# A change to a kernel

A Trainium2 kernel in raw Bass. Each change is traced through the code before it is run; then its result is given, and at the end why.

## The inputs

From the reference program:

~~~python
kernel_name = 'mk_adaln_ffn_d1_seqx_r4_e3c43f'
~~~

The reference program's inputs, by name, type and shape:

~~~text
x: float32 [16, 256, 512]
cond_2048: float32 [16, 512]
L0_cond_W_emb: float32 [512, 1024]
L0_cond_b_emb: float32 [1024]
L0_cond_g_norm: float32 [512]
L0_cond_W_qkv: float32 [512, 1536]
L0_cond_g_q: float32 [32]
L0_cond_g_k: float32 [32]
L0_cond_W_out: float32 [512, 512]
L0_ffn_w_fc: float32 [2048, 512]
L0_ffn_w_proj: float32 [512, 2048]
~~~

## The kernel

This version passes the check below. Parts that the changes do not touch are left out, as marked.

~~~python
from contextlib import ExitStack
import concourse.bass as bass
from concourse import mybir
F32 = mybir.dt.float32
F32R = mybir.dt.float32r
F16 = mybir.dt.float16
BF16 = mybir.dt.bfloat16
ACT = mybir.ActivationFunctionType
ALU = mybir.AluOpType
AX = mybir.AxisListType.X
P = 128
B, N, D = 16, 256, 512
HEADS = 16
DH = D // HEADS
F = 4 * D
TT = N // P
KT = D // P
FT = F // P
HPG = P // DH
GROUPS = HEADS // HPG
QKV_W = 3 * D
EPS = 1e-6
LOGIT_SCALE = DH ** -0.5
UNITS = FT // 2
VW = DH + 1
MROW = 3 * DH
STACK_ROWS = MROW + 1
ROW_COPIES = 4
LO_Q, HI_Q, HI_K, LO_K = range(4)
V_SCALE = 16.0
WO_SCALE = 16.0
XN_SCALE = 16.0
Y_SCALE = V_SCALE * WO_SCALE
PIECES = [(0, 0), (0, 1), (1, 0), (1, 1)]
MAX_AFTER_PART = [(), (0, 1), (2, 3), (4, 5)]
MAX_AFTER_UNIT = [(6, 7), (8, 9), (10, 11), (12, 13), (14, 15), (), (), ()]
MAX_TURN_UNIT = 5
BEHIND = 2
QKV = [[("qkv", n, k) for k in range(KT)] for n in range(4)]
V = [[("v", t, k) for k in range(KT)] for t in range(TT)]
PROJ0, PROJ1 = [[("proj", t, e) for e in range(UNITS)] for t in range(TT)]
EARLY = 2
FILLER = [QKV[1][0:2], QKV[1][2:4], PROJ1[0:2], PROJ1[2:3],
          QKV[2][0:2], QKV[2][2:3], QKV[2][3:4] + PROJ1[3:4], PROJ1[4:5],
          QKV[3][0:2], QKV[3][2:4], PROJ1[5:6], PROJ1[6:7],
          V[0][0:2], V[0][2:3], V[0][3:4] + PROJ1[7:8], PROJ0[0:EARLY]]
END = V[1][0:1] + [HEADS - 2] + V[1][1:2] + [HEADS - 1] + V[1][2:4]
SQUARE_AT = {0: 0, 2: 1, 7: 2, 10: 3}
NORM_AT = {3: 0, 5: 1, 10: 2, 12: 3}
TURN_AT = {4: ("piece", 0), 5: ("stats", 0), 6: ("heads", 0), 7: ("piece", 1), 8: ("rms", 0),
           10: ("heads", 1), 11: ("piece", 2), 13: ("piece", 3), 14: ("heads", 2)}
FOLD_AT, STAT_AT, OUT1_AT, RMS_AT = 2, 8, 15, 3
FC_AT = {0: (0, 1), 6: (2,), 7: (3,)}
ABS_AT = {8: 0, 10: 1, 12: 2, 14: 3}
def place(h):
    return h % HPG * GROUPS + h // HPG
def nth(b, per, k):
    return b * per + k
def tile_no(t):
    return TT - t
def live(b):
    return b is not None and not (isinstance(b, int) and b < 0)
def stages(i):
    if not isinstance(i, int):
        return i - 2, i - 1, i, i + 1, i + 2
    return tuple(b if 0 <= b < B else None for b in range(i - 2, i + 3))
def turn_uses(i):
    _, ffn, att, qkv, pre = stages(i)
    runs = {"y": ffn, "stats": ffn, "max": att, "heads": att, "piece": qkv, "rms": pre}
    uses = [("y", 0), ("y", 1), ("max", 0)] + [TURN_AT[slot] for slot in sorted(TURN_AT)] + [("heads", 3)]
    return [use for use in uses if runs[use[0]] is not None]
FULL = len(turn_uses(1))
def turn_base(i):
    if isinstance(i, int):
        return sum(len(turn_uses(j)) for j in range(-2, i))
    return (i - 1) * FULL + turn_base(1)
def turn(i, use):
    return turn_base(i) + turn_uses(i if isinstance(i, int) else 1).index(use)
def adaln_ffn_kernel(nc, x, xT, condT, w_emb, b_emb, g_norm, g_qk, w_qkv, w_out, w_fcT, w_projT, out):
    with ExitStack() as ctx:
        def sb(name, shape, dt=F32):
            return ctx.enter_context(nc.sbuf_tensor(name, shape, dt))
        def bank(name):
            return ctx.enter_context(nc.psum_tensor(name, [P, 512], F32))
        def sem(name):
            return ctx.enter_context(nc.semaphore(name))
        wq_hi = sb("wq_hi", [P, KT, QKV_W], F32R)
        wq_lo = sb("wq_lo", [P, KT, QKV_W], F32R)
        wo_hi = sb("wo_hi", [P, KT, D], F16)
        wo_lo = sb("wo_lo", [P, KT, D], F16)
# ... lines 91 to 95 left out
        half = sb("half", [P, HEADS])
# ... lines 97 to 101 left out
        mod_a = sb("mod_a", [P, KT, B])
        mod_s = sb("mod_s", [P, KT, B])
        cur_a = sb("cur_a", [P, KT])
        cur_s = sb("cur_s", [P, KT])
# ... lines 106 to 113 left out
        xT_sb = sb("xT_sb", [P, KT, N])
        xtok = sb("xtok", [P, TT, D])
        xres = sb("xres", [P, TT, D])
        junk = sb("junk", [P, D], BF16)
        ssx = sb("ssx", [P, TT])
        msx = sb("msx", [P, TT])
        rx = sb("rx", [P, TT])
        xn_hi = sb("xn_hi", [P, KT, N], F32R)
        xn_lo = sb("xn_lo", [P, KT, N], F32R)
# ... lines 123 to 138 left out
        oT_hi = sb("oT_hi", [P, GROUPS, N], F16)
        oT_lo = sb("oT_lo", [P, GROUPS, N], F16)
        bn = sb("bn", [P, TT, 6])
        mv = sb("mv", [P, TT, 2])
        var1 = sb("var1", [P, TT])
        rs1 = sb("rs1", [P, TT])
        nb1 = sb("nb1", [P, TT])
# ... lines 146 to 170 left out
        PROJ_ORDER = (3, 0, 1, 2)
        QB = [bank("QA"), bank("QB")]
        T = bank("T")
        SB = [bank("SA"), bank("SB")]
        PV = bank("PV")
        FB = [bank("F0"), bank("F1")]
# ... lines 177 to 181 left out
        ld_xT = sem("ld_xT")
        ld_xtok = sem("ld_xtok")
# ... lines 184 to 205 left out
        y_done = sem("y_done")
# ... lines 207 to 212 left out
        vproj_done = sem("vproj_done")
        turned = sem("turned")
        ssx_r = sem("ssx_r")
        xn1_r = sem("xn1_r")
# ... lines 217 to 220 left out
        xhi_r = sem("xhi_r")
# ... lines 222 to 228 left out
        mv_r = sem("mv_r")
        var1_r = sem("var1_r")
        nb1_r = sem("nb1_r")
        vlo_r = sem("vlo_r")
        max_r = sem("max_r")
        hlo_r = sem("hlo_r")
        cur_a_r = sem("cur_a_r")
        cur_s_r = sem("cur_s_r")
        msx_r = sem("msx_r")
        u_r = sem("u_r")
        xlo_r = sem("xlo_r")
# ... lines 240 to 251 left out
        unturned = sem("unturned")
        rs1_r = sem("rs1_r")
        rx_r = sem("rx_r")
# ... lines 255 to 274 left out
        def nothing():
            pass
        C_POOL = 5
        block = ctx.enter_context(nc.Block())
        @block.sync
        def _(sp):
            for dst, src in ((cond_sb[:, :, :], condT.rearrange("(k p) b -> p k b", p=P)),
                             (bemb_sb[:, :], b_emb), (gn_sb[:, :], g_norm), (gqk_sb[:, :], g_qk)):
                sp.dma_start(dst, src).then_inc(ld_const, 16)
            sp.dma_start(emb_raw.rearrange("p (k n) -> p k n", k=KT),
                         w_emb.rearrange("(k p) n -> p k n", p=P)).then_inc(ld_emb, 16)
            def weights():
                for k in range(KT):
                    sp.dma_start(wq_raw[k], w_qkv[k * P:(k + 1) * P, :]).then_inc(ld_wq[k], 16)
                sp.dma_start(wo_raw.rearrange("p (k n) -> p k n", k=KT),
                             w_out.rearrange("(k p) n -> p k n", p=P)).then_inc(ld_wo, 16)
                for k in (2, 3, 0, 1):
                    if k < 2:
                        sp.wait_ge(wq_l, KT)
                    sp.dma_start(ffn_raw[0][k], w_fcT[k * P:(k + 1) * P, :]).then_inc(ld_ffn[k], 16)
            def proj_weights():
                for k in range(4):
                    sp.wait_ge(s_tern, k if k == 3 else min(k + 1, 2))
                    if k == 2:
                        sp.wait_ge(wo_h, 2)
                    sp.dma_start(ffn_raw[1][k].rearrange("p (k n) -> p k n", k=KT),
                                 w_projT[k * KT * P:(k + 1) * KT * P, :].rearrange("(k p) n -> p k n", p=P)
                                 ).then_inc(ld_ffn[k], 16)
            def iteration(i):
                late, ffn, att, qkv, pre = stages(i)
                if pre is not None:
                    if live(pre - 1):
                        sp.wait_ge(ssx_r, nth(pre - 1, TT, TT))
                    sp.dma_start(xtok[:, :, :], x_t[pre]).then_inc(ld_xtok, 16)
                    if live(pre - 1):
                        sp.wait_ge(xlo_r, nth(pre - 1, KT, KT))
                    sp.dma_start(xT_sb[:, :, :], xT[pre]).then_inc(ld_xT, 16)
                if late is not None:
                    sp.wait_ge(out_r, nth(late, TT, TT))
                    sp.dma_start(out_t[late], xres[:, :, :]).then_inc(st_out, 16)
                if ffn is not None:
                    if live(ffn - 1):
                        sp.wait_ge(st_out, nth(ffn - 1, 16, 16))
                    sp.dma_start(xres[:, :, :], x_t[ffn]).then_inc(ld_xres, 16)
                if att is not None:
                    sp.wait_ge(unturned, turn(i, ("max", 0)) + 1)
                    sp.dma_start(stk[MROW:MROW + 1, :, 0, :], mrow[0:HEADS, :]).then_inc(dma_m, 16)
                if isinstance(i, int) and i == 0:
                    proj_weights()
                if qkv is not None:
                    sp.wait_ge(unturned, turn(i, ("piece", 3)) + 1)
                    if att is not None:
                        sp.wait_ge(s_done, nth(att, HEADS, HEADS))
                    else:
                        sp.wait_ge(emb_done, 1)
                    for j in range(HPG):
                        src, dst = slice(DH * j, DH * j + DH), slice(GROUPS * j, GROUPS * j + GROUPS)
                        for w in range(2):
                            sp.dma_start(stk[0:DH, dst, w, :], qkT[src, :, HI_Q + w, :]).then_inc(dma_stk[j], 16)
                        for c, first in ((1, LO_Q), (2, HI_Q)):
                            sp.dma_start(stk[DH * c:DH * c + DH, dst, :, :], qkT[src, :, first:first + 3:2, :]
                                         ).then_inc(dma_stk[j], 16)
# ... lines 337 to 344 left out
            for i in range(B - 2, B + 2):
                iteration(i)
            sp.wait_ge(st_out, nth(B - 1, 16, 16))
        @block.gpsimd
        def _(pool):
            pool.memset(ident[:, :], 0.0).then_inc(c_id, 1)
            pool.wait_ge(c_id, 1)
            pool.affine_select(out=ident[:, :], in_=ident[:, :], compare_op=ALU.not_equal, fill=1.0, base=0,
                               pattern=[[-1, P]], channel_multiplier=1).then_inc(c_pool, 1)
            pool.memset(ones[:, :], 1.0).then_inc(c_pool, 1)
            pool.memset(ones16[:, :], 1.0).then_inc(c_pool, 1)
            pool.memset(half[:, :], -0.5).then_inc(c_pool, 1)
            pool.memset(v_hi[:, :, :, DH:VW], 1.0).then_inc(c_pool, 1)
            pool.wait_ge(c_pool, C_POOL)
            def iteration(i):
                late, ffn, att, qkv, pre = stages(i)
                if ffn is not None:
                    pool.wait_ge(var1_r, nth(ffn, 1, 1))
                    pool.tensor_tensor(rs1[:, :], var1[:, :], half[:, 0:TT], ALU.pow).then_inc(rs1_r, 1)
                if ffn is not None:
                    if live(ffn - 1):
                        pool.wait_ge(fold_r, nth(ffn - 1, 1, 1))
                    for n in range(1, UNITS):
                        for s, (src, ready) in enumerate(((hg, gelu_r), (hq, hsq_r))):
                            pool.wait_ge(ready, nth(ffn, UNITS, n + 1))
                            if n == 1:
                                a = src[:, 0, :]
                            else:
                                pool.wait_ge(sum_r, nth(ffn, 2 * (UNITS - 1), 2 * (n - 2) + s + 1))
                                a = acc[:, s, :]
                            pool.tensor_tensor(acc[:, s, :], a, src[:, n % 2, :], ALU.add).then_inc(sum_r, 1)
                for h in range(HEADS):
                    if h == RMS_AT and pre is not None:
                        pool.wait_ge(msx_r, nth(pre, 1, 1))
                        pool.tensor_tensor(rx[:, :], msx[:, :], half[:, 0:TT], ALU.pow).then_inc(rx_r, 1)
                    if h in SQUARE_AT and qkv is not None:
                        n = SQUARE_AT[h]
                        pool.wait_ge(msq_r, nth(qkv, 4, n + 1))
                        pool.tensor_tensor(rqk[:, n % 2, :], msq[:, n % 2, :], half[:, :], ALU.pow
                                           ).then_inc(rqk_r, 1)
                    if h == STAT_AT - 3 and ffn is not None:
                        pool.wait_ge(var2_r, nth(ffn, 2, 2))
                        pool.tensor_tensor(rs2[:, :], var2[:, :], half[:, 0:TT], ALU.pow).then_inc(rs2_r, 1)
            run(pool, iteration, nothing, nothing, nothing)
        @block.tensor
        def _(pe):
            pe.wait_ge(c_pool, C_POOL)
# ... lines 392 to 399 left out
            def weight_sums(w):
                pe.wait_ge(s_mod, 2 * KT)
                pe.wait_ge(s_abs, 4 * (w + 1))
                pe.matmul(FB[w][:, 0:4], ones[:, :], parts[:, w, :], start=True, stop=True).then_inc(s_tot, 1)
            def column_sums():
                weight_sums(1)
                pe.wait_ge(s_tern, 8)
                for k in range(FT):
                    mm = pe.matmul(FB[0][:, :], ones16[:, :], proj_t[:, k, :], start=(k == 0), stop=(k == FT - 1))
                mm.then_inc(s_cs, 1)
            def split_mm(dst, x_hi, x_lo, w_hi, w_lo, first, last):
                pe.matmul(dst, x_hi, w_hi, start=first, stop=False)
                pe.matmul(dst, x_hi, w_lo, start=False, stop=False)
                return pe.matmul(dst, x_lo, w_hi, start=False, stop=last)
            def qkv_mm(dst, t, n, k):
                return split_mm(dst, xn_hi[:, k, t * P:(t + 1) * P], xn_lo[:, k, t * P:(t + 1) * P],
                                wq_hi[:, k, n * D:(n + 1) * D], wq_lo[:, k, n * D:(n + 1) * D],
                                k == 0, k == KT - 1)
            def iteration(i):
                late, ffn, att, qkv, pre = stages(i)
                def open_turn(use):
                    before = turn(i, use)
                    if not (isinstance(before, int) and before == 0):
                        pe.wait_ge(unturned, before)
                def value_proj(t, k):
                    if k == 0:
                        pe.wait_ge(qkn_r, nth(qkv, 4, 3 + t))
                    mm = qkv_mm(QB[t][:, :], t, 2, k)
                    if k == KT - 1:
                        mm.then_inc(vproj_done, 1)
                def second(b, t, e):
                    if e == 0:
                        pe.wait_ge(gelu_r, nth(b, UNITS, UNITS))
                        pe.wait_ge(hlo_r, nth(b, UNITS, UNITS))
                    for k in range(2 * e, 2 * e + 2):
                        col = (k % 2) * N + t * P
                        pe.matmul(FB[t][:, :], hs[:, 0, k // 2, col:col + P], proj_t[:, k, :],
                                  start=(k == 0), stop=False)
                        mm = pe.matmul(FB[t][:, :], hs[:, 1, k // 2, col:col + P], proj_t[:, k, :],
                                       start=False, stop=(k == FT - 1))
                    if e == UNITS - 1:
                        mm.then_inc(proj_done, 1)
                def y_turn(t):
                    pe.wait_ge(xn1_r, nth(ffn, TT, t + 1))
                    open_turn(("y", t))
                    for k in range(KT):
                        mm = pe.transpose(T[:, k * P:(k + 1) * P], xn1[:, t, k * P:(k + 1) * P], ident[:, :])
                    mm.then_inc(turned, 1)
                def row_max(k):
                    if k % GROUPS == 0:
                        pe.wait_ge(dma_stk[k // GROUPS], nth(att, 16 * ROW_COPIES, 16 * ROW_COPIES))
                    if k < 2:
                        if live(att - 1):
                            pe.wait_ge(phi_r, nth(att - 1, HEADS, HEADS - 1 + k))
                    else:
                        pe.wait_ge(max_r, nth(att, HEADS, k - 1))
                    for t in range(TT):
                        mm = pe.matmul(SB[k % 2][:, t * N:(t + 1) * N], stk[0:MROW, k, 0, t * P:(t + 1) * P],
                                       stk[0:MROW, k, 1, :], start=True, stop=True)
                    mm.then_inc(max_done, 1)
# ... lines 460 to 486 left out
                def heads_turn(g):
                    pe.wait_ge(o_r, nth(att, GROUPS, g + 1))
                    open_turn(("heads", g))
                    for t in range(TT):
                        mm = pe.transpose(T[:, t * P:(t + 1) * P], o_sb[:, g % 2, t, :], ident[:, :])
                    mm.then_inc(turned, 1)
                def between(item):
                    kind, n, c = item
                    if kind == "qkv" and qkv is not None:
                        t, w = PIECES[n]
                        if n == 0 and c == 0:
                            pe.wait_ge(xlo_r, nth(qkv, KT, KT))
                            if isinstance(qkv, int) and qkv == 0:
                                pe.wait_ge(wq_l, KT)
                        if c == 0:
                            if n >= 2:
                                pe.wait_ge(qkn_r, nth(qkv, 4, n - 1))
                            elif ffn is not None:
                                pe.wait_ge(xn1_r, nth(ffn, TT, n + 1))
                            elif live(qkv - 1):
                                pe.wait_ge(vlo_r, nth(qkv - 1, TT, n + 1))
                        mm = qkv_mm(QB[n % 2][:, :], t, w, c)
                        if c == KT - 1:
# ... lines 510 to 514 left out
                    if kind == "v" and qkv is not None:
                        value_proj(n, c)
                if ffn is not None:
                    pe.wait_ge(unturned, turn_base(i) - 1)
                    if isinstance(ffn, int) and ffn == 0:
                        pe.wait_ge(wo_h, 2)
                    for ks in (range(KT - 1), (KT - 1,)):
                        for t in range(TT):
                            if ks[0] == KT - 1 and t == 0:
                                pe.wait_ge(unturned, turn_base(i))
                            if ks[0] == 0:
                                if att is not None:
                                    pe.wait_ge(vlo_r, nth(att, TT, t + 1))
                                else:
                                    pe.wait_ge(xn1_r, nth(ffn - 1, TT, t + 1))
                            for k in ks:
                                mm = split_mm(QB[t][:, :], oT_hi[:, k, t * P:(t + 1) * P],
                                              oT_lo[:, k, t * P:(t + 1) * P],
                                              wo_hi[:, k, :], wo_lo[:, k, :], k == 0, k == KT - 1)
                            if ks[0] == KT - 1:
                                mm.then_inc(y_done, 1)
                for c in range(4):
                    if late is not None:
                        for e in range(max(2 * c, EARLY), 2 * c + 2):
                            second(late, 0, e)
                    if ffn is not None and c >= 2:
                        y_turn(c - 2)
                    if att is not None:
                        for k in MAX_AFTER_PART[c]:
                            row_max(k)
                for n in range(UNITS):
                    if ffn is not None:
                        if n == 0:
                            pe.wait_ge(unturned, turn(i, ("y", 1)) + 1)
                        if n >= 2:
                            pe.wait_ge(gelu_r, nth(ffn, UNITS, n - 1))
# ... lines 551 to 612 left out
        def _(act):
            def qkv_weights():
                for k in range(KT):
                    act.wait_ge(ld_wq[k], 16)
                    act.activation(wq_hi[:, k, :], wq_raw[k], ACT.Identity).then_inc(wq_h, 1)
            def magnitudes(w, k):
                n = 4 * w + ((k + 2) % 4 if w == 0 else k)
                act.wait_ge(ld_ffn[k], 16 * (w + 1))
                if n:
                    act.wait_ge(s_abs, n)
                act.activation(acc[:, :, :].rearrange("p s n -> p (s n)").bitcast(BF16), ffn_raw[w][k], ACT.Abs,
                               accum_out=parts[:, w, k:k + 1]).then_inc(s_abs, 1)
            def weights():
                act.wait_ge(wo_i, KT)
                act.activation(wo_hi[:, :, :].rearrange("p k n -> p (k n)"), wo_raw, ACT.Identity,
                               scale=WO_SCALE).then_inc(wo_h, 1)
                for k in (2, 3, 0, 1):
                    magnitudes(0, k)
            def iteration(i):
                late, ffn, att, qkv, pre = stages(i)
                if qkv is not None:
                    act.wait_ge(cur_s_r, nth(qkv, 1, 1))
                    if live(qkv - 1):
                        act.wait_ge(vproj_done, nth(qkv - 1, TT, TT))
                    act.wait_ge(unturned, turn(i - 1, ("rms", 0)) + 1)
                    for k in range(KT):
                        act.activation(xn_hi[:, k, :], u[:, k, :], ACT.Identity, bias=cur_s[:, k:k + 1]
                                       ).then_inc(xhi_r, 1)
                if ffn is not None:
                    act.wait_ge(nb1_r, nth(ffn, 1, 1))
                    for t in range(TT):
                        act.wait_ge(y_done, nth(ffn, TT, t + 1))
                        act.activation(xn1[:, t, :], QB[t][:, :], ACT.Identity, bias=nb1[:, t:t + 1],
                                       scale=rs1[:, t:t + 1]).then_inc(xn1_r, 1)
                if ffn is not None:
                    for t in range(TT):
                        act.wait_ge(turned, turn(i, ("y", t)) + 1)
                        if live(ffn - 1) and t == 0:
                            act.wait_ge(fc_done, nth(ffn - 1, UNITS, UNITS))
                        act.activation(yT_hi[:, :, t * P:(t + 1) * P], T[:, :].rearrange("p (k n) -> p k n", k=KT),
                                       ACT.Copy).then_inc(yhi_r, 1)
                for n in range(UNITS):
                    if ffn is not None:
                        last = nth(ffn, UNITS, n - 1) if n >= 2 else None
                        act.wait_ge(fc_done, nth(ffn, UNITS, n + 1))
                        if n >= 2:
                            act.wait_ge(hlo_r, last)
                            act.wait_ge(sum_r, nth(ffn, 2 * (UNITS - 1), max(2 * (n - 2), 1)))
# ... lines 661 to 670 left out
                        if n >= 2:
                            act.wait_ge(sum_r, nth(ffn, 2 * (UNITS - 1), 2 * max(n - 2, 1)))
                        act.activation(hq[:, n % 2, :], hg[:, n % 2, :], ACT.Square).then_inc(hsq_r, 1)
                for h in range(HEADS):
                    if isinstance(i, int) and i == 0 and h in ABS_AT:
                        magnitudes(1, ABS_AT[h])
                    if h == RMS_AT and pre is not None:
                        act.wait_ge(ld_xtok, nth(pre, 16, 16))
                        if live(pre - 1):
                            act.wait_ge(msx_r, nth(pre - 1, 1, 1))
                        for t in range(TT):
                            if t or live(pre - 1):
                                act.wait_ge(ssx_r, nth(pre, TT, t) if t else nth(pre - 1, TT, TT))
                            act.activation(junk[:, :], xtok[:, t, :], ACT.Square, accum_out=ssx[:, t:t + 1]
                                           ).then_inc(ssx_r, 1)
                    if att is not None:
                        act.wait_ge(s_done, nth(att, HEADS, h + 1))
                        if h >= 2:
                            act.wait_ge(plo_r, nth(att, HEADS, h - 1))
                        elif live(att - 1):
                            act.wait_ge(plo_r, nth(att - 1, HEADS, HEADS - 1 + h))
# ... lines 692 to 700 left out
                    if h in SQUARE_AT and qkv is not None:
                        n = SQUARE_AT[h]
                        act.wait_ge(qk_done, nth(qkv, 4, n + 1))
                        if n >= 2 or live(qkv - 1):
                            act.wait_ge(ssq_r, nth(qkv, 4, n - 1) if n >= 2 else nth(qkv - 1, 4, 3 + n))
                        act.activation(sq[:, n % 2, :], QB[n % 2][:, :], ACT.Square).then_inc(qsq_r, 1)
                    kind, n = TURN_AT.get(h, (None, 0))
                    if kind == "piece" and qkv is not None:
                        t, w = PIECES[n]
                        act.wait_ge(turned, turn(i, ("piece", n)) + 1)
                        if n == 0 and live(qkv - 1):
                            for j in range(HPG):
                                act.wait_ge(dma_stk[j], nth(qkv - 1, 16 * ROW_COPIES, 16 * ROW_COPIES))
                        act.activation(qkT[:, :, (HI_Q, HI_K)[w], t * P:(t + 1) * P], T[:, :].rearrange("p (k n) -> p k n", k=KT),
                                       ACT.Identity, scale=g_k[:, 0:1] if w else 1.0).then_inc(qkhi_r, 1)
                    if kind == "heads" and att is not None:
                        heads_hi(i, att, n)
# ... lines 718 to 723 left out
            def value_hi(b, t):
                act.wait_ge(vproj_done, nth(b, TT, t + 1))
                if live(b - 1):
                    act.wait_ge(pv_done, nth(b - 1, HEADS, HEADS))
                act.activation(v_hi[:, t, :, 0:DH], QB[t][:, :].rearrange("p (h d) -> p h d", h=HEADS),
                               ACT.Copy, scale=V_SCALE).then_inc(vhi_r, 1)
            def heads_hi(i, att, g):
                act.wait_ge(turned, turn(i, ("heads", g)) + 1)
                if live(att - 1) and g == 0:
                    act.wait_ge(y_done, nth(att - 1, TT, TT))
                act.activation(oT_hi[:, g, :], T[:, 0:N], ACT.Copy).then_inc(ohi_r, 1)
# ... lines 735 to 737 left out
        def _(dve):
# ... lines 739 to 750 left out
            def qkv_weights():
                for k in range(KT):
                    dve.wait_ge(wq_h, k + 1)
                    dve.tensor_tensor(wq_lo[:, k, :], wq_raw[k], wq_hi[:, k, :].bitcast(F32), ALU.subtract
                                      ).then_inc(wq_l, 1)
                dve.wait_ge(emb_done, 1)
                dve.memset(stk[MROW:STACK_ROWS, :, 1, :], 1.0).then_inc(s_ones, 1)
# ... lines 758 to 780 left out
            def first_weights():
                dve.wait_ge(ld_wo, 16)
                for k in range(KT):
                    blk = wo_raw[:, k * D + k * P:k * D + (k + 1) * P]
                    dve.tensor_tensor(blk, blk, ident[:, :], ALU.add).then_inc(wo_i, 1)
                dve.wait_ge(wo_h, 1)
                dve.scalar_tensor_tensor(wo_lo[:, :, :].rearrange("p k n -> p (k n)"), wo_raw, WO_SCALE,
                                         wo_hi[:, :, :].rearrange("p k n -> p (k n)"), ALU.mult, ALU.subtract
                                         ).then_inc(wo_h, 1)
                magnitude(0)
# ... lines 791 to 802 left out
            def value_lo(b, t):
                dve.wait_ge(vhi_r, nth(b, TT, t + 1))
                dve.scalar_tensor_tensor(v_lo[:, t, :, :], QB[t][:, :].rearrange("p (h d) -> p h d", h=HEADS), V_SCALE,
                                         v_hi[:, t, :, 0:DH], ALU.mult, ALU.subtract).then_inc(vlo_r, 1)
            def row_max(att, k):
                dve.wait_ge(max_done, nth(att, HEADS, k + 1))
                dve.tensor_reduce(rowmax[:, :, k:k + 1].rearrange("p t o -> p (t o)"),
                                  SB[k % 2][:, :].rearrange("p (t n) -> p t n", t=TT), AX, ALU.max
                                  ).then_inc(max_r, 1)
            def heads_out(att, g):
                dve.wait_ge(pv_done, nth(att, HEADS, HPG * (g + 1)))
                pv = PV[:, 0:TT * HPG * VW].rearrange("p (t j w) -> p t j w", t=TT, j=HPG)
                if g or live(att - 1):
                    dve.wait_ge(o_r, nth(att, GROUPS, g) if g else nth(att - 1, GROUPS, GROUPS))
                dve.reciprocal(rden[:, :, :], pv[:, :, :, DH]).then_inc(rden_r, 1)
                dve.wait_ge(rden_r, nth(att, GROUPS, g + 1))
                dve.tensor_tensor(o_sb[:, g % 2, :, :].rearrange("p t (j d) -> p t j d", j=HPG), pv[:, :, :, 0:DH],
                                  rden[:, :, :].unsqueeze(3).to_broadcast([P, TT, HPG, DH]), ALU.mult
                                  ).then_inc(o_r, 1)
            def heads_lo(att, g):
                dve.wait_ge(ohi_r, nth(att, GROUPS, g + 1))
                dve.tensor_tensor(oT_lo[:, g, :], T[:, 0:N], oT_hi[:, g, :], ALU.subtract).then_inc(unturned, 1)
            def result(b, t):
                dve.wait_ge(proj_done, nth(b, TT, tile_no(t)))
                if t:
                    dve.wait_ge(c_r, nth(b, 2, 2))
                    dve.wait_ge(ld_xres, nth(b, 16, 16))
                if t == 0 or live(b - 1):
                    dve.wait_ge(out_r, nth(b, TT, 1) if t == 0 else nth(b - 1, TT, TT))
                dve.scalar_tensor_tensor(res[:, :], colsum[:, :], c1[:, t:t + 1], FB[t][:, :],
                                         ALU.mult, ALU.subtract).then_inc(res_r, 1)
                dve.wait_ge(res_r, nth(b, TT, tile_no(t)))
                dve.scalar_tensor_tensor(xres[:, t, :], res[:, :], c2[:, t:t + 1], xres[:, t, :],
                                         ALU.mult, ALU.add).then_inc(out_r, 1)
            def iteration(i):
                late, ffn, att, qkv, pre = stages(i)
                if qkv is not None:
                    if live(qkv - 1):
                        dve.wait_ge(xlo_r, nth(qkv - 1, KT, KT))
                    dve.tensor_copy(cur_s[:, :], mod_s[:, :, bass.ds(qkv, 1)].rearrange("p k o -> p (k o)")
                                    ).then_inc(cur_s_r, 1)
                    dve.wait_ge(cur_s_r, nth(qkv, 1, 1))
                    for k in range(KT):
                        dve.wait_ge(xhi_r, nth(qkv, KT, k + 1))
                        dve.scalar_tensor_tensor(xn_lo[:, k, :], u[:, k, :], cur_s[:, k:k + 1],
                                                 xn_hi[:, k, :].bitcast(F32), ALU.add, ALU.subtract
                                                 ).then_inc(xlo_r, 1)
                if ffn is not None:
                    for t in range(TT):
                        dve.wait_ge(y_done, nth(ffn, TT, t + 1))
                        dve.bn_stats(bn[:, t, :], QB[t][:, :]).then_inc(bn_r, 1)
                    for t in range(TT):
                        dve.wait_ge(c_pool, C_POOL)
                        dve.wait_ge(bn_r, nth(ffn, TT, t + 1))
                        dve.bn_aggr(mv[:, t, :], bn[:, t, :]).then_inc(mv_r, 1)
                    dve.wait_ge(mv_r, nth(ffn, TT, TT))
                    dve.tensor_scalar(var1[:, :], mv[:, :, 1], 1.0 / XN_SCALE ** 2, EPS * (Y_SCALE / XN_SCALE) ** 2,
                                      ALU.mult, ALU.add).then_inc(var1_r, 1)
                if ffn is not None:
                    dve.wait_ge(rs1_r, nth(ffn, 1, 1))
                    dve.scalar_tensor_tensor(nb1[:, :], mv[:, :, 0], -1.0, rs1[:, :], ALU.mult, ALU.mult
                                             ).then_inc(nb1_r, 1)
                for c in range(4):
                    if att is not None:
                        for k in MAX_AFTER_PART[c]:
                            row_max(att, k)
                    if ffn is not None and c >= 2:
                        half_y = slice((c - 2) * P, (c - 1) * P)
                        dve.wait_ge(yhi_r, nth(ffn, TT, c - 1))
                        dve.tensor_tensor(yT_lo[:, :, half_y], T[:, :].rearrange("p (k n) -> p k n", k=KT),
                                          yT_hi[:, :, half_y], ALU.subtract).then_inc(unturned, 1)
                if late is not None:
                    result(late, 0)
                for n in range(UNITS):
                    if isinstance(i, int) and i == 0:
                        for k in FC_AT.get(n, ()):
                            ternary(0, k)
                    if att is not None:
                        for k in MAX_AFTER_UNIT[n]:
                            row_max(att, k)
                    if ffn is not None:
                        dve.wait_ge(hhi_r, nth(ffn, UNITS, n + 1))
                        dve.scalar_tensor_tensor(hs[:, 1, n, :], hg[:, n % 2, :], g_inv[:, 0:1], hs[:, 0, n, :],
                                                 ALU.mult, ALU.subtract).then_inc(hlo_r, 1)
                    if n == MAX_TURN_UNIT and att is not None:
                        dve.wait_ge(turned, turn(i, ("max", 0)) + 1)
                        if live(att - 1):
                            dve.wait_ge(dma_m, nth(att - 1, 16, 16))
                        dve.tensor_scalar(mrow[0:HEADS, :], T[0:HEADS, 0:N], -1.0, None, ALU.mult
                                          ).then_inc(unturned, 1)
                for h in range(HEADS):
                    if att is not None:
                        dve.wait_ge(phi_r, nth(att, HEADS, h + 1))
                        if h > BEHIND or live(att - 1):
                            dve.wait_ge(pv_done, nth(att, HEADS, h - BEHIND) if h > BEHIND else
                                        nth(att - 1, HEADS, HEADS))
                        dve.tensor_tensor(p_lo[:, h % (BEHIND + 1), :, :], p32[:, h % 2, :, :], p_hi[:, h % (BEHIND + 1), :, :],
                                          ALU.subtract).then_inc(plo_r, 1)
                    if h == RMS_AT and pre is not None:
                        if live(pre - 1):
                            dve.wait_ge(xlo_r, nth(pre - 1, KT, KT))
                        dve.tensor_copy(cur_a[:, :], mod_a[:, :, bass.ds(pre, 1)].rearrange("p k o -> p (k o)")
                                        ).then_inc(cur_a_r, 1)
                        dve.wait_ge(ssx_r, nth(pre, TT, TT))
                        dve.tensor_scalar(msx[:, :], ssx[:, :], 1.0 / D, EPS, ALU.mult, ALU.add).then_inc(msx_r, 1)
                    if h in SQUARE_AT and qkv is not None:
                        n = SQUARE_AT[h]
                        dve.wait_ge(qsq_r, nth(qkv, 4, n + 1))
                        if n >= 2 or live(qkv - 1):
                            dve.wait_ge(msq_r, nth(qkv, 4, n - 1) if n >= 2 else nth(qkv - 1, 4, 3 + n))
                        dve.tensor_reduce(ssq[:, n % 2, :], sq[:, n % 2, :].rearrange("p (h d) -> p h d", h=HEADS),
                                          AX, ALU.add).then_inc(ssq_r, 1)
                        dve.wait_ge(ssq_r, nth(qkv, 4, n + 1))
                        dve.tensor_scalar(msq[:, n % 2, :], ssq[:, n % 2, :], 1.0 / DH, EPS, ALU.mult, ALU.add
# ... lines 917 to 927 left out
                    if kind == "piece" and qkv is not None:
# ... lines 929 to 932 left out
                        if w:
                            dve.scalar_tensor_tensor(lo, src, g_k[:, 0:1], hi, ALU.mult, ALU.subtract
                                                     ).then_inc(unturned, 1)
                        else:
                            dve.tensor_tensor(lo, src, hi, ALU.subtract).then_inc(unturned, 1)
                    if kind == "rms" and pre is not None:
                        dve.wait_ge(turned, turn(i, ("rms", 0)) + 1)
                        dve.wait_ge(cur_a_r, nth(pre, 1, 1))
                        dve.wait_ge(ld_xT, nth(pre, 16, 16))
                        for k in range(KT):
                            dve.scalar_tensor_tensor(u[:, k, :], xT_sb[:, k, :], cur_a[:, k:k + 1], T[:, 0:N],
                                                     ALU.mult, ALU.mult).then_inc(u_r if k < KT - 1 else unturned, 1)
                    if kind == "heads" and att is not None:
                        heads_lo(att, n)
# ... lines 947 to 977 left out
def kernel(x, cond_2048, L0_cond_W_emb, L0_cond_b_emb, L0_cond_g_norm, L0_cond_W_qkv, L0_cond_g_q, L0_cond_g_k,
# ... lines 979 to 983 left out
    def columns(v):
        return np.asarray(v).reshape(-1, P).T
    inputs = {
# ... lines 987 to 992 left out
        "g_qk": np.stack([np.tile(np.asarray(g), HPG) for g in (L0_cond_g_q, L0_cond_g_k)], axis=1),
# ... lines 994 to 1000 left out
    args = [nc.dram_tensor(k, a.shape, mybir.dt.from_np(a.dtype), kind="ExternalInput").ap()
            for k, a in arrays.items()]
    out = nc.dram_tensor("out", (B, N, D), F32, kind="ExternalOutput").ap()
# ... lines 1004 to 1007 left out
~~~

## The check

Each version is built for the chip and then run in the instruction-level simulator with its race detector on. The run must end, and the outputs must be finite and agree with the reference within bounds. A version can fail by a data race, a semaphore race, a deadlock, NaN or inf, wrong values, a read of memory that it has not written, or a refusal by the build. The simulator fills memory that was never written with NaN and refuses most reads of bytes that still belong to an earlier tile.

## Change 1, to the kernel above

~~~diff
--- before.py
+++ after.py
@@ -32,24 +32,24 @@
 XN_SCALE = 16.0
 Y_SCALE = V_SCALE * WO_SCALE
 PIECES = [(0, 0), (0, 1), (1, 0), (1, 1)]
-MAX_AFTER_PART = [(), (0, 1), (2, 3), (4, 5)]
-MAX_AFTER_UNIT = [(6, 7), (8, 9), (10, 11), (12, 13), (14, 15), (), (), ()]
-MAX_TURN_UNIT = 5
+MAX_AFTER_PART = [(), (), (0, 1), (2, 3)]
+MAX_AFTER_UNIT = [(4, 5), (6, 7), (8, 9), (10, 11), (12, 13), (14, 15), (), ()]
+MSX_UNIT, XLO_UNIT, MAX_TURN_UNIT = 2, 5, 6
 BEHIND = 2
 QKV = [[("qkv", n, k) for k in range(KT)] for n in range(4)]
 V = [[("v", t, k) for k in range(KT)] for t in range(TT)]
 PROJ0, PROJ1 = [[("proj", t, e) for e in range(UNITS)] for t in range(TT)]
-EARLY = 2
-FILLER = [QKV[1][0:2], QKV[1][2:4], PROJ1[0:2], PROJ1[2:3],
-          QKV[2][0:2], QKV[2][2:3], QKV[2][3:4] + PROJ1[3:4], PROJ1[4:5],
-          QKV[3][0:2], QKV[3][2:4], PROJ1[5:6], PROJ1[6:7],
-          V[0][0:2], V[0][2:3], V[0][3:4] + PROJ1[7:8], PROJ0[0:EARLY]]
+EARLY = 4
+FILLER = [QKV[1][0:2], QKV[1][2:4], PROJ1[0:2], PROJ1[2:4],
+          QKV[2][0:2], QKV[2][2:3], QKV[2][3:4] + PROJ1[4:5], PROJ1[5:6],
+          QKV[3][0:2], QKV[3][2:4], PROJ1[6:7], PROJ1[7:8],
+          V[0][0:2], PROJ0[0:2], V[0][2:3] + PROJ0[2:3], V[0][3:4] + PROJ0[3:4]]
 END = V[1][0:1] + [HEADS - 2] + V[1][1:2] + [HEADS - 1] + V[1][2:4]
 SQUARE_AT = {0: 0, 2: 1, 7: 2, 10: 3}
 NORM_AT = {3: 0, 5: 1, 10: 2, 12: 3}
 TURN_AT = {4: ("piece", 0), 5: ("stats", 0), 6: ("heads", 0), 7: ("piece", 1), 8: ("rms", 0),
            10: ("heads", 1), 11: ("piece", 2), 13: ("piece", 3), 14: ("heads", 2)}
-FOLD_AT, STAT_AT, OUT1_AT, RMS_AT = 2, 8, 15, 3
+FOLD_AT, RMS_AT, STAT_AT, OUT1_AT = 2, 3, 8, 14
 FC_AT = {0: (0, 1), 6: (2,), 7: (3,)}
 ABS_AT = {8: 0, 10: 1, 12: 2, 14: 3}
 def place(h):
@@ -306,9 +306,6 @@
                     if live(pre - 1):
                         sp.wait_ge(ssx_r, nth(pre - 1, TT, TT))
                     sp.dma_start(xtok[:, :, :], x_t[pre]).then_inc(ld_xtok, 16)
-                    if live(pre - 1):
-                        sp.wait_ge(xlo_r, nth(pre - 1, KT, KT))
-                    sp.dma_start(xT_sb[:, :, :], xT[pre]).then_inc(ld_xT, 16)
                 if late is not None:
                     sp.wait_ge(out_r, nth(late, TT, TT))
                     sp.dma_start(out_t[late], xres[:, :, :]).then_inc(st_out, 16)
@@ -316,6 +313,10 @@
                     if live(ffn - 1):
                         sp.wait_ge(st_out, nth(ffn - 1, 16, 16))
                     sp.dma_start(xres[:, :, :], x_t[ffn]).then_inc(ld_xres, 16)
+                if pre is not None:
+                    if live(pre - 1):
+                        sp.wait_ge(xlo_r, nth(pre - 1, KT, KT))
+                    sp.dma_start(xT_sb[:, :, :], xT[pre]).then_inc(ld_xT, 16)
                 if att is not None:
                     sp.wait_ge(unturned, turn(i, ("max", 0)) + 1)
                     sp.dma_start(stk[MROW:MROW + 1, :, 0, :], mrow[0:HEADS, :]).then_inc(dma_m, 16)
@@ -359,8 +360,10 @@
             def iteration(i):
                 late, ffn, att, qkv, pre = stages(i)
                 if ffn is not None:
-                    pool.wait_ge(var1_r, nth(ffn, 1, 1))
-                    pool.tensor_tensor(rs1[:, :], var1[:, :], half[:, 0:TT], ALU.pow).then_inc(rs1_r, 1)
+                    for t in range(TT):
+                        pool.wait_ge(var1_r, nth(ffn, TT, t + 1))
+                        pool.tensor_tensor(rs1[:, t:t + 1], var1[:, t:t + 1], half[:, 0:1], ALU.pow
+                                           ).then_inc(rs1_r, 1)
                 if ffn is not None:
                     if live(ffn - 1):
                         pool.wait_ge(fold_r, nth(ffn - 1, 1, 1))
@@ -374,14 +377,14 @@
                                 a = acc[:, s, :]
                             pool.tensor_tensor(acc[:, s, :], a, src[:, n % 2, :], ALU.add).then_inc(sum_r, 1)
                 for h in range(HEADS):
-                    if h == RMS_AT and pre is not None:
-                        pool.wait_ge(msx_r, nth(pre, 1, 1))
-                        pool.tensor_tensor(rx[:, :], msx[:, :], half[:, 0:TT], ALU.pow).then_inc(rx_r, 1)
                     if h in SQUARE_AT and qkv is not None:
                         n = SQUARE_AT[h]
                         pool.wait_ge(msq_r, nth(qkv, 4, n + 1))
                         pool.tensor_tensor(rqk[:, n % 2, :], msq[:, n % 2, :], half[:, :], ALU.pow
                                            ).then_inc(rqk_r, 1)
+                    if h == RMS_AT and pre is not None:
+                        pool.wait_ge(msx_r, nth(pre, 1, 1))
+                        pool.tensor_tensor(rx[:, :], msx[:, :], half[:, 0:TT], ALU.pow).then_inc(rx_r, 1)
                     if h == STAT_AT - 3 and ffn is not None:
                         pool.wait_ge(var2_r, nth(ffn, 2, 2))
                         pool.tensor_tensor(rs2[:, :], var2[:, :], half[:, 0:TT], ALU.pow).then_inc(rs2_r, 1)
@@ -518,27 +521,26 @@
                     pe.wait_ge(unturned, turn_base(i) - 1)
                     if isinstance(ffn, int) and ffn == 0:
                         pe.wait_ge(wo_h, 2)
-                    for ks in (range(KT - 1), (KT - 1,)):
-                        for t in range(TT):
-                            if ks[0] == KT - 1 and t == 0:
-                                pe.wait_ge(unturned, turn_base(i))
-                            if ks[0] == 0:
-                                if att is not None:
-                                    pe.wait_ge(vlo_r, nth(att, TT, t + 1))
-                                else:
-                                    pe.wait_ge(xn1_r, nth(ffn - 1, TT, t + 1))
-                            for k in ks:
-                                mm = split_mm(QB[t][:, :], oT_hi[:, k, t * P:(t + 1) * P],
-                                              oT_lo[:, k, t * P:(t + 1) * P],
-                                              wo_hi[:, k, :], wo_lo[:, k, :], k == 0, k == KT - 1)
-                            if ks[0] == KT - 1:
-                                mm.then_inc(y_done, 1)
+                    for t, k in [(0, k) for k in range(KT - 1)] + [(1, 0), (0, KT - 1)] + [(1, k) for k in range(1, KT)]:
+                        if (t, k) == (0, KT - 1):
+                            pe.wait_ge(unturned, turn_base(i))
+                        if k == 0:
+                            if att is not None:
+                                pe.wait_ge(vlo_r, nth(att, TT, t + 1))
+                            else:
+                                pe.wait_ge(xn1_r, nth(ffn - 1, TT, t + 1))
+                        mm = split_mm(QB[t][:, :], oT_hi[:, k, t * P:(t + 1) * P], oT_lo[:, k, t * P:(t + 1) * P],
+                                      wo_hi[:, k, :], wo_lo[:, k, :], k == 0, k == KT - 1)
+                        if k == KT - 1:
+                            mm.then_inc(y_done, 1)
                 for c in range(4):
+                    if ffn is not None and c == 3:
+                        y_turn(1)
                     if late is not None:
                         for e in range(max(2 * c, EARLY), 2 * c + 2):
                             second(late, 0, e)
-                    if ffn is not None and c >= 2:
-                        y_turn(c - 2)
+                    if ffn is not None and c == 2:
+                        y_turn(0)
                     if att is not None:
                         for k in MAX_AFTER_PART[c]:
                             row_max(k)
@@ -630,18 +632,9 @@
                     magnitudes(0, k)
             def iteration(i):
                 late, ffn, att, qkv, pre = stages(i)
-                if qkv is not None:
-                    act.wait_ge(cur_s_r, nth(qkv, 1, 1))
-                    if live(qkv - 1):
-                        act.wait_ge(vproj_done, nth(qkv - 1, TT, TT))
-                    act.wait_ge(unturned, turn(i - 1, ("rms", 0)) + 1)
-                    for k in range(KT):
-                        act.activation(xn_hi[:, k, :], u[:, k, :], ACT.Identity, bias=cur_s[:, k:k + 1]
-                                       ).then_inc(xhi_r, 1)
                 if ffn is not None:
-                    act.wait_ge(nb1_r, nth(ffn, 1, 1))
                     for t in range(TT):
-                        act.wait_ge(y_done, nth(ffn, TT, t + 1))
+                        act.wait_ge(nb1_r, nth(ffn, TT, t + 1))
                         act.activation(xn1[:, t, :], QB[t][:, :], ACT.Identity, bias=nb1[:, t:t + 1],
                                        scale=rs1[:, t:t + 1]).then_inc(xn1_r, 1)
                 if ffn is not None:
@@ -651,6 +644,23 @@
                             act.wait_ge(fc_done, nth(ffn - 1, UNITS, UNITS))
                         act.activation(yT_hi[:, :, t * P:(t + 1) * P], T[:, :].rearrange("p (k n) -> p k n", k=KT),
                                        ACT.Copy).then_inc(yhi_r, 1)
+                if qkv is not None:
+                    act.wait_ge(cur_s_r, nth(qkv, 1, 1))
+                    if live(qkv - 1):
+                        act.wait_ge(vproj_done, nth(qkv - 1, TT, TT))
+                    act.wait_ge(unturned, turn(i - 1, ("rms", 0)) + 1)
+                    for k in range(KT):
+                        act.activation(xn_hi[:, k, :], u[:, k, :], ACT.Identity, bias=cur_s[:, k:k + 1]
+                                       ).then_inc(xhi_r, 1)
+                if pre is not None:
+                    act.wait_ge(ld_xtok, nth(pre, 16, 16))
+                    if live(pre - 1):
+                        act.wait_ge(msx_r, nth(pre - 1, 1, 1))
+                    for t in range(TT):
+                        if t or live(pre - 1):
+                            act.wait_ge(ssx_r, nth(pre, TT, t) if t else nth(pre - 1, TT, TT))
+                        act.activation(junk[:, :], xtok[:, t, :], ACT.Square, accum_out=ssx[:, t:t + 1]
+                                       ).then_inc(ssx_r, 1)
                 for n in range(UNITS):
                     if ffn is not None:
                         last = nth(ffn, UNITS, n - 1) if n >= 2 else None
@@ -674,15 +684,6 @@
                 for h in range(HEADS):
                     if isinstance(i, int) and i == 0 and h in ABS_AT:
                         magnitudes(1, ABS_AT[h])
-                    if h == RMS_AT and pre is not None:
-                        act.wait_ge(ld_xtok, nth(pre, 16, 16))
-                        if live(pre - 1):
-                            act.wait_ge(msx_r, nth(pre - 1, 1, 1))
-                        for t in range(TT):
-                            if t or live(pre - 1):
-                                act.wait_ge(ssx_r, nth(pre, TT, t) if t else nth(pre - 1, TT, TT))
-                            act.activation(junk[:, :], xtok[:, t, :], ACT.Square, accum_out=ssx[:, t:t + 1]
-                                           ).then_inc(ssx_r, 1)
                     if att is not None:
                         act.wait_ge(s_done, nth(att, HEADS, h + 1))
                         if h >= 2:
@@ -841,36 +842,33 @@
                         dve.wait_ge(xlo_r, nth(qkv - 1, KT, KT))
                     dve.tensor_copy(cur_s[:, :], mod_s[:, :, bass.ds(qkv, 1)].rearrange("p k o -> p (k o)")
                                     ).then_inc(cur_s_r, 1)
-                    dve.wait_ge(cur_s_r, nth(qkv, 1, 1))
-                    for k in range(KT):
-                        dve.wait_ge(xhi_r, nth(qkv, KT, k + 1))
-                        dve.scalar_tensor_tensor(xn_lo[:, k, :], u[:, k, :], cur_s[:, k:k + 1],
-                                                 xn_hi[:, k, :].bitcast(F32), ALU.add, ALU.subtract
-                                                 ).then_inc(xlo_r, 1)
+                if pre is not None:
+                    if live(pre - 1):
+                        dve.wait_ge(unturned, turn(i - 1, ("rms", 0)) + 1)
+                    dve.tensor_copy(cur_a[:, :], mod_a[:, :, bass.ds(pre, 1)].rearrange("p k o -> p (k o)")
+                                    ).then_inc(cur_a_r, 1)
                 if ffn is not None:
                     for t in range(TT):
                         dve.wait_ge(y_done, nth(ffn, TT, t + 1))
                         dve.bn_stats(bn[:, t, :], QB[t][:, :]).then_inc(bn_r, 1)
-                    for t in range(TT):
                         dve.wait_ge(c_pool, C_POOL)
                         dve.wait_ge(bn_r, nth(ffn, TT, t + 1))
                         dve.bn_aggr(mv[:, t, :], bn[:, t, :]).then_inc(mv_r, 1)
-                    dve.wait_ge(mv_r, nth(ffn, TT, TT))
-                    dve.tensor_scalar(var1[:, :], mv[:, :, 1], 1.0 / XN_SCALE ** 2, EPS * (Y_SCALE / XN_SCALE) ** 2,
-                                      ALU.mult, ALU.add).then_inc(var1_r, 1)
-                if ffn is not None:
-                    dve.wait_ge(rs1_r, nth(ffn, 1, 1))
-                    dve.scalar_tensor_tensor(nb1[:, :], mv[:, :, 0], -1.0, rs1[:, :], ALU.mult, ALU.mult
-                                             ).then_inc(nb1_r, 1)
+                        dve.wait_ge(mv_r, nth(ffn, TT, t + 1))
+                        dve.tensor_scalar(var1[:, t:t + 1], mv[:, t, 1:2], 1.0 / XN_SCALE ** 2,
+                                          EPS * (Y_SCALE / XN_SCALE) ** 2, ALU.mult, ALU.add).then_inc(var1_r, 1)
+                        dve.wait_ge(rs1_r, nth(ffn, TT, t + 1))
+                        dve.scalar_tensor_tensor(nb1[:, t:t + 1], mv[:, t, 0:1], -1.0, rs1[:, t:t + 1],
+                                                 ALU.mult, ALU.mult).then_inc(nb1_r, 1)
                 for c in range(4):
-                    if att is not None:
-                        for k in MAX_AFTER_PART[c]:
-                            row_max(att, k)
                     if ffn is not None and c >= 2:
                         half_y = slice((c - 2) * P, (c - 1) * P)
                         dve.wait_ge(yhi_r, nth(ffn, TT, c - 1))
                         dve.tensor_tensor(yT_lo[:, :, half_y], T[:, :].rearrange("p (k n) -> p k n", k=KT),
                                           yT_hi[:, :, half_y], ALU.subtract).then_inc(unturned, 1)
+                    if att is not None:
+                        for k in MAX_AFTER_PART[c]:
+                            row_max(att, k)
                 if late is not None:
                     result(late, 0)
                 for n in range(UNITS):
@@ -884,6 +882,16 @@
                         dve.wait_ge(hhi_r, nth(ffn, UNITS, n + 1))
                         dve.scalar_tensor_tensor(hs[:, 1, n, :], hg[:, n % 2, :], g_inv[:, 0:1], hs[:, 0, n, :],
                                                  ALU.mult, ALU.subtract).then_inc(hlo_r, 1)
+                    if n == MSX_UNIT and pre is not None:
+                        dve.wait_ge(ssx_r, nth(pre, TT, TT))
+                        dve.tensor_scalar(msx[:, :], ssx[:, :], 1.0 / D, EPS, ALU.mult, ALU.add).then_inc(msx_r, 1)
+                    if n == XLO_UNIT and qkv is not None:
+                        dve.wait_ge(cur_s_r, nth(qkv, 1, 1))
+                        for k in range(KT):
+                            dve.wait_ge(xhi_r, nth(qkv, KT, k + 1))
+                            dve.scalar_tensor_tensor(xn_lo[:, k, :], u[:, k, :], cur_s[:, k:k + 1],
+                                                     xn_hi[:, k, :].bitcast(F32), ALU.add, ALU.subtract
+                                                     ).then_inc(xlo_r, 1)
                     if n == MAX_TURN_UNIT and att is not None:
                         dve.wait_ge(turned, turn(i, ("max", 0)) + 1)
                         if live(att - 1):
@@ -898,13 +906,6 @@
                                         nth(att - 1, HEADS, HEADS))
                         dve.tensor_tensor(p_lo[:, h % (BEHIND + 1), :, :], p32[:, h % 2, :, :], p_hi[:, h % (BEHIND + 1), :, :],
                                           ALU.subtract).then_inc(plo_r, 1)
-                    if h == RMS_AT and pre is not None:
-                        if live(pre - 1):
-                            dve.wait_ge(xlo_r, nth(pre - 1, KT, KT))
-                        dve.tensor_copy(cur_a[:, :], mod_a[:, :, bass.ds(pre, 1)].rearrange("p k o -> p (k o)")
-                                        ).then_inc(cur_a_r, 1)
-                        dve.wait_ge(ssx_r, nth(pre, TT, TT))
-                        dve.tensor_scalar(msx[:, :], ssx[:, :], 1.0 / D, EPS, ALU.mult, ALU.add).then_inc(msx_r, 1)
                     if h in SQUARE_AT and qkv is not None:
                         n = SQUARE_AT[h]
                         dve.wait_ge(qsq_r, nth(qkv, 4, n + 1))
~~~

### Trace

1. The diff, in order.
   - Constants: `row_max` moves two parts later and `MAX_TURN_UNIT` becomes 6. `MSX_UNIT` 2 and `XLO_UNIT` 5 are new. `EARLY` becomes 4, `FILLER` is reshuffled (banks FB and QB), and `OUT1_AT` becomes 14.
   - SP: the `xT_sb` load moves behind the `xres` load.
   - Pool: `rs1` per tile, two increments of `rs1_r`. `rx` moves behind the square block.
   - PE: y products (QB) reordered; `y_turn(1)` before `second` at c=3.
   - ACT: `xn_hi` and the Square into `junk`/`ssx` move to just after `yT_hi`; `xn1` waits only on `nb1_r`.
   - DVE: `cur_a` at iteration start; statistics per tile; `yT_lo` before `row_max`; `msx` in unit 2, `xn_lo` in unit 5.

2. Row-max lists. The new lists hold 0..3 in the parts and 4..15 in units 0..5, sixteen in order. The turn at unit 6 follows head 15. PE `row_max(k)` waits `max_r` for k-1 items, that is head k-2 reduced. DVE reduces in the same order, so k=4 in unit 0 needs head 2, done in part 3. Consistent.

3. Filler. PROJ1 is [0:2], [2:4], [4:5], [5:6], [6:7], [7:8], each chunk once, ending at slot 11. PROJ0 is [0:2], [2:3], [3:4], matching `EARLY` 4. V[0] is [0:2], [2:3], [3:4]. QKV 1 to 3 remain at slots 0 to 9. `second(late, 0, e)` covers 4,5 at c=2 and 6,7 at c=3. Tile 0 thus accumulates e=0..7 once each in FB[0]. `result(ffn, 1)` at head 14 follows PROJ1[7] at slot 11, and `proj_done` 1 of 2 is tile 1 since `tile_no(1)` is 1. Is FB[0] free at slot 13? `second` at e=0 waits for all `gelu_r` and `hlo_r`. Some other users of FB[0] are not printed.

4. Per-tile statistics. For ffn=0: y_done 1, bn_stats, bn_aggr, var1_r 1, rs1_r 1, nb1_r 1, then tile 1 reaches 2. For ffn=7: var1_r 15, then 16. Pool waits `nth(ffn, TT, t + 1)`, the same numbers. DVE waits rs1_r before it writes nb1, and Pool needs only var1_r, so there is no cycle. All operands are [P,1] in SBUF, legal for Pool.

5. Does dropping `y_done` on ACT expose QB[t]? ACT waits nb1_r for t+1, which DVE raises after y_done t+1 and after its own bn_stats read of that bank. Both the PE write and the DVE read are ordered before the ACT read. PE may write QB[1] while QB[0] is read, but these are separate banks, so the collision rule in the Trainium skill's PSUM page is kept.

6. Next trip: can mv, rs1 or nb1 be overwritten while still read? DVE waits y_done of ffn. PE reached that after `y_turn` of ffn-1 waited for both xn1_r, and ACT had by then read rs1 and nb1. Pool waits var1_r, downstream of the same chain. Closed.

7. y product order: (0,0),(0,1),(0,2),(1,0), wait `turn_base(i)`, (0,3), (1,1),(1,2),(1,3). Group k=3 of oT is read only after that wait, and tile 1 reaches k=3 later. Start and stop flags follow k, and the two open groups lie in different banks. y_done rises for tile 0, then tile 1.

8. T bank. y_turn(0), then DVE yT_lo(0) before row_max(0,1); y_turn(1) waits unturned from it. ACT runs xn1 0, xn1 1, yT_hi 0, yT_hi 1. PE y_turn(1) needs xn1_r 2, which needs y_done 2, issued earlier. DVE part 3 waits yhi_r 2 before rows 2,3, while PE issues y_turn(1) before those rows. No cycle.

9. xn_hi on ACT waits cur_s_r, vproj_done of the previous batch and unturned of the previous rms turn. All come from the previous iteration or DVE's first instruction. xn_lo comes later behind xhi_r, so vproj_done covers it too. cur_s is overwritten only after xlo_r.

10. cur_a. Its old wait on xlo_r goes; the new one is `unturned` at the previous rms turn, raised by the last u instruction, the same completion ACT trusts for all of u. If symbolic i reached 1, the formula for i-1=0 would use FULL, while iteration 0 lacks y0, y1 and stats. All three precede rms, so the distance from rms to the end, and hence the number, is right.

11. The removed xlo_r wait also ordered the new u writes after the xn_lo reads on DVE. The rms block waits `ld_xT` for pre, and SP issues that load only after `wait_ge(xlo_r, nth(pre - 1, KT, KT))`, which is qkv of this iteration. Closed by that line.

12. ssx and msx. ACT waits ld_xtok, SP's first transfer of the iteration, and msx_r of the previous batch. DVE reads ssx in unit 2 after ssx_r 2. Can msx be overwritten under Pool's `rx`? DVE passed the previous `turned` of rms. The PE line that should wait rx_r lies in the omitted range, but the old placement relied on the same ordering. The first trip i=-2 runs with only pre set: ssx, msx, cur_a, then the head loop. Every producer exists.

13. SP order. The `xT_sb` load waits for xlo_r from unit 5. In front of it stand out_r of late, from DVE before the units, and st_out. Behind it the max row waits for unit 6. Neither feeds unit 5. `ld_xres` is used at head 14 and ld_xT at head 8. In iteration 0 `proj_weights` still comes after.

14. The most exposed place: PE waits for xlo_r at QKV[0] chunk 0. DVE unit 5 first needs rows 14, 15 and hhi_r of unit 5. If PE issued that chunk before rows 14, 15 of unit 5, the two queues would block each other. The placement is within the omitted `iteration` lines. The printed filler starts with QKV[1], so QKV[0] lies before the head slots; nothing printed puts it before unit 5's rows.

15. Forecast: all printed chains close. The riskiest new access is the late xn_lo, with u rewritten afterwards, and it is closed by the `ld_xT` wait behind xlo_r. The remaining risk is a hang at PE's first qkv chunk, or an unprinted reader of the changed counts. A pass is expected.

Verdict before the run: it passes the check (chance of passing: 77 in 100).

### Result

The version passed the check.

## Why change 1 passed

A near version failed with a data race:

~~~text
RaceCondition: Single-core race (core 0)
WRITE(cur_a) without proper synchronization with prior op READ(cur_a) which is DVE instruction #13, but this WRITE is only synchronized with DVE instructions through #12.
Prior Instruction I-6518 : DVE TensorScalarPtr wait:S[ld_xT]>=16 out=[dt.float32@xT_sb_set:[[1024, 128], [1, 256]]] in=[dt.float32@xT_sb_set:[[1024, 128], [1, 256]], dt.float32@cur_a_set:[[4, 128], [1, 1]], dt.float32@T_set:[[512, 128], [1, 256]]] op0=AluOpType.mult reverse0=False op1=AluOpType.mult reverse1=False apply_transpose=False is_tensor_scalar_addr=False is_scalar_tensor_tensor=True is_tensor_tensor_scan=False negate_second_output=False  update:S[u_r]++1
[cut]
~~~

From that version to this one (the hunks that bear on the fault; 9 others are left out):

~~~diff
--- before.py
+++ after.py
@@ -843,10 +844,8 @@
                                     ).then_inc(cur_s_r, 1)
                 if pre is not None:
-                    if live(pre - 2):
-                        dve.wait_ge(xlo_r, nth(pre - 2, KT, KT))
+                    if live(pre - 1):
+                        dve.wait_ge(unturned, turn(i - 1, ("rms", 0)) + 1)
                     dve.tensor_copy(cur_a[:, :], mod_a[:, :, bass.ds(pre, 1)].rearrange("p k o -> p (k o)")
                                     ).then_inc(cur_a_r, 1)
-                    dve.wait_ge(ssx_r, nth(pre, TT, TT))
-                    dve.tensor_scalar(msx[:, :], ssx[:, :], 1.0 / D, EPS, ALU.mult, ALU.add).then_inc(msx_r, 1)
                 if ffn is not None:
                     for t in range(TT):
~~~

The most breakable place is the early write of `cur_a`. Before the change DVE copied it at `RMS_AT` behind `xlo_r` of `pre - 1`. Now it opens the iteration, before those `xlo_r` increments exist. Its last readers are the four products into `u` of the previous rms turn; three raise `u_r`, the last raises `unturned`. The line that holds is `dve.wait_ge(unturned, turn(i - 1, ("rms", 0)) + 1)`.

The near version waited `xlo_r` of `pre - 2` instead, a batch whose `xn_lo` work precedes that rms turn, so it covers none of the four reads. At `pre` = 1 its guard `live(pre - 2)` is false and there is no wait at all. The message fits: the reader waits `S[ld_xT]>=16`, the value for batch 0, and updates `u_r`, so it is one of the first three products.

The deciding rule comes from the message: a write must be synchronised past the earlier read even when both are on DVE; queue order alone is not accepted. The value waited for is right at `i` = 1: `FULL` is 13 with rms at index 7, iteration 0 has 10 turns with rms at index 4, and both give a turn number of `turn_base(1)` - 6, so the wait is for `turn_base(1)` - 5.

The later rewrite of `u` stays behind `xn_lo` through `ld_xT`, whose load waits on `xlo_r`.

On a chip. No chip run of this version is shown, and a pass in the simulator leaves that open.

The trace in hindsight. The forecast was right. Step 10 decided it: it saw that the `xlo_r` wait was gone, named `unturned` from the last product as the replacement, and checked the count at iteration 0. The near run confirms that this wait is needed. Step 1 is wrong in one detail: `row_max` moves one part later, not two (heads 0 and 1 go from part 1 to part 2, and the units shift by one as well); step 2 works from the right lists. The other steps hold up. Step 14 rested on left-out lines for where PE issues the first qkv chunk, step 12 on an unprinted PE wait for `rx_r`, and step 3 left other users of `FB[0]` open; the simulator pass settles these for the simulator only. The last step ranked `xn_lo` and `u` as the riskiest access, while the run shows `cur_a` as the tight one.

To carry over. When a small per-iteration operand copy is moved ahead of its old wait, find the last instruction that reads the old value, even on the same engine, and check that the new wait counts that instruction's completion, including the first trips where a `live` guard drops the wait.
